# A change to a kernel

A Trainium2 kernel in raw Bass. Each change is traced through the code before it is run; then its result is given, and at the end why.

## The inputs

From the reference program:

~~~python
kernel_name = 'mk_conv_seq_d2_conv_nchw256_r2_a0c261'
~~~

The reference program's inputs, by name, type and shape:

~~~text
x: float32 [8, 128, 64, 64]
L0_conv_sa_wq: float32 [128, 128]
L0_conv_sa_wk: float32 [128, 128]
L0_conv_sa_wv: float32 [128, 128]
L0_conv_sa_wf: float32 [128, 128]
L0_conv_sa_bf: float32 [128]
L0_conv_ca_wq: float32 [128, 128]
L0_conv_ca_wk: float32 [128, 128]
L0_conv_ca_wv: float32 [128, 128]
L0_conv_ca_wf: float32 [128, 128]
L0_conv_ca_bf: float32 [128]
L0_conv_ln_self_g: float32 [128]
L0_conv_ln_self_b: float32 [128]
L0_conv_ln_cross_g: float32 [128]
L0_conv_ln_cross_b: float32 [128]
L0_conv_ffn_w1: float32 [128, 512]
L0_conv_ffn_b1: float32 [512]
L0_conv_ffn_w2: float32 [512, 128]
L0_conv_ffn_b2: float32 [128]
L0_conv_ln_out_g: float32 [128]
L0_conv_ln_out_b: float32 [128]
L1_conv_weight: float32 [128, 128, 3, 3]
L1_conv_gamma: float32 [128]
L1_conv_beta: float32 [128]
~~~

## The kernel

This version passes the check below. Parts that the changes do not touch are left out, as marked.

~~~python
from contextlib import ExitStack
from collections import namedtuple
import concourse.bass as bass
from concourse import mybir
ALU = mybir.AluOpType
ACT = mybir.ActivationFunctionType
AX = mybir.AxisListType
F32 = mybir.dt.float32
F16 = mybir.dt.float16
BF16 = mybir.dt.bfloat16
IMAGES, C, H, W = 8, 128, 64, 64
WIN = 8
TOK = WIN * WIN
HEADS = 8
DH = C // HEADS
STRIPS = H // WIN
ALL = IMAGES * STRIPS
SW = WIN * W
PAIRS = SW // (2 * TOK)
DOWN = 4
LH = H // DOWN
LT = LH * LH
LPAIRS = LT // (2 * TOK)
STRIDE = WIN // DOWN
KP = LH - STRIDE + WIN
KR = KP * WIN
DF = 512
FB = DF // C
VC = 34
MAP = W + 2
TAPS = 9
EPS = 1e-5
QS = DH ** -0.5
CHUNK = 1024
CHUNKS = H * W // CHUNK
RING = 4
LAG = 16
LOW_AFTER = 20
Unit = namedtuple("Unit", "kind no seq at pairs b slot first")
SELF = dict(load=-10.3, q=-7.8, q_hi=-7.6, q_lo=-7.45, q_move=-7.0, k=-6.8, k_hi=-6.6, k_lo=-6.45, k_move=-6.0,
            v=-5.8, v_hi=-5.6, v_lo=-5.45, v_move=-5.0, turn=4.16, turned=4.24, resid=5.2, project=6.2,
            stats=6.5, rstd=6.55, apply=6.9, spread=7.56, spread_out=7.66, store=8.0, pool=8.6)
CROSS = dict(load=-10.3, q=-7.8, q_hi=-7.6, q_lo=-7.45, q_move=-7.0, k_take=-6.9, k_move=-6.0, v_fetch=-5.0,
# ... lines 44 to 47 left out
LOW = dict(make_low=-9.6, q=-8.8, q_hi=-8.65, q_lo=-8.5, q_move=-8.0, k=-7.6, k_hi=-7.4, k_lo=-7.25, k_move=-6.8,
# ... lines 49 to 52 left out
LAST_CONV = dict(conv=15.6, conv_take=15.9, conv_stats=16.2)
def units_in_order():
    row = []
# ... lines 56 to 59 left out
    at, main, first, lows = 0, 0, 0, []
    for kind, no in kinds:
        if lows and at >= lows[0][1]:
            image = lows.pop(0)[0]
            row.append(Unit("low", image, len(row), at, LPAIRS, 2, 0, first))
            at, first = at + LPAIRS, first + LPAIRS
        row.append(Unit(kind, no, len(row), at, PAIRS, main % 2, main % RING, first))
        if kind == "self" and no % STRIPS == STRIPS - 1:
            lows.append((no // STRIPS, at + LOW_AFTER))
        at, main, first = at + PAIRS, main + 1, first + PAIRS
    return row
def stages_in_order(units):
    row = []
    for u in units:
        offsets = {"self": SELF, "cross": CROSS, "low": LOW}[u.kind]
        strip = u.no % STRIPS
        for stage, after in offsets.items():
            if not stage.startswith("conv"):
                row.append((u.at + after, stage, u, None))
            elif strip:
                row.append((u.at + after, stage, u, u.no - 1))
        if u.kind == "cross" and strip == STRIPS - 1:
            for stage, after in LAST_CONV.items():
                row.append((u.at + after, stage, u, u.no))
        for k in range(u.pairs):
            row.append((u.at + k - 1.0, "scores", u, k))
            row.append((u.at + k - 0.98, "exp", u, k))
            row.append((u.at + k - 0.96, "prob_lo", u, k))
            row.append((u.at + k - 1.95, "rough", u, k))
            row.append((u.at + k + 0.5, "weigh", u, k))
    row.sort(key=lambda r: r[0])
    return [r[1:] for r in row]
def attention_conv(nc, x, wq, wk, wv, wf, bias_rows, columns, w1, w2, convw, consts, out):
    units = units_in_order()
    order = stages_in_order(units)
    def numbered(*stages):
        found = {}
        for stage, u, what in order:
            if stage in stages:
                found[stage, u.seq, what] = len(found) + 1
        return found
    proj_no = numbered("q", "k", "v", "kk0", "kk1", "vv0", "vv1")
    turn_no = numbered("turn", "spread", "out")
    hid_no = numbered("h0", "h1", "h2", "h3", "conv")
    y_no = numbered("project")
    qmove_no = numbered("q_move")
# ... lines 106 to 126 left out
        for name, of in (("turn", before_turn), ("spread", before_spread), ("resid", before_resid)):
# ... lines 128 to 140 left out
    for u in units:
        if u.kind != "low":
            in_slot[u.seq] = last.get(("x", u.slot))
            last["x", u.slot] = u
    def pair_no(u, k):
        return u.first + k + 1
    def last_pair(u):
        return u.first + u.pairs
    def walk(stages):
        for stage, u, what in order:
            if stage in stages:
                if what is None:
                    stages[stage](u)
                else:
                    stages[stage](u, what)
    with ExitStack() as ctx:
        def sb(name, shape, dt=F32):
            return ctx.enter_context(nc.sbuf_tensor(name, shape, dt))
        def bank(name):
            return ctx.enter_context(nc.psum_tensor(name, [128, 512], F32))
        def sem(name):
            return ctx.enter_context(nc.semaphore(name))
        self_out = nc.dram_tensor("self_out", (ALL, C, SW), F32, kind="Internal").ap()
        ffn_out = nc.dram_tensor("ffn_out", (IMAGES, C, H * W), F32, kind="Internal").ap()
        values_out = nc.dram_tensor("values_out", (IMAGES, 2, KR, 2 * 4 * PAIRS * VC), F16, kind="Internal").ap()
# ... lines 166 to 168 left out
        columns_sb = sb("columns_sb", [128, 8 + FB])
        gain, shift = columns_sb[:, 0:3], columns_sb[:, 3:6]
        b1_sb, bn_sb = columns_sb[:, 6:6 + FB], columns_sb[:, 6 + FB:8 + FB]
        consts_sb = sb("consts_sb", [128, 128 + 8])
        ident, half_neg, eps = consts_sb[:, 0:128], consts_sb[:, 128:132], consts_sb[:, 132:136]
        convs = sb("convs", [128, TAPS, C], BF16)
        identb = sb("identb", [128, 128], BF16)
        ones2 = sb("ones2", [128, 128], F16)
        brow = sb("brow", [128, 3, PAIRS, C], F16)
        brow_f = sb("brow_f", [1, 3 * C])
        brow_hi = sb("brow_hi", [1, 3 * C], F16)
        brow_lo = sb("brow_lo", [1, 3 * C], F16)
        xin = sb("xin", [128, RING, SW])
        xlow = sb("xlow", [128, LT])
        q_flat = sb("q_flat", [128, 2, 2, PAIRS * TOK], F16)
        k_flat = sb("k_flat", [128, 2, 2, TOK, PAIRS], F16)
        q_flat_low = sb("q_flat_low", [128, 2, 2, LPAIRS * TOK], F16)
        k_flat_low = sb("k_flat_low", [128, 2, 2, TOK, LPAIRS], F16)
        v_flat = sb("v_flat", [128, 2, 4 * PAIRS, VC], F16)
        v_flat_low = sb("v_flat_low", [128, 2, 4 * LPAIRS, VC], F16)
        qs = [sb(f"qs{b}", [128, HEADS, PAIRS, TOK], F16) for b in range(2)]
        qs += [sb("qs2", [128, HEADS, LPAIRS, TOK], F16)]
        ks = [sb(f"ks{b}", [128, HEADS, 2, TOK, PAIRS], F16) for b in range(2)]
        ks += [sb("ks2", [128, HEADS, 2, TOK, LPAIRS], F16)]
        vb = [sb(f"vb{b}", [128, 2, 2, 4 * PAIRS, VC], F16) for b in range(2)]
        vb += [sb("vb2", [128, 2, 2, 4 * LPAIRS, VC], F16)]
        negmax = sb("negmax", [128, 2, 8], BF16)
        prob = sb("prob", [128, 2, 512])
        prob_hi = sb("prob_hi", [128, 2, 512], F16)
        prob_lo = sb("prob_lo", [128, 2, 512], F16)
        rden = sb("rden", [128, 2, 4, 2])
        onorm = sb("onorm", [128, 2, PAIRS, C])
        oT = sb("oT", [128, SW])
        stats = sb("stats", [128, PAIRS, 6])
        mv = sb("mv", [128, PAIRS, 2])
        vareps = sb("vareps", [128, PAIRS])
        rstd = sb("rstd", [128, PAIRS])
        xn = sb("xn", [128, SW])
        stats2 = sb("stats2", [128, PAIRS, 6])
# ... lines 208 to 216 left out
        kvx = sb("kvx", [128, 2, PAIRS, LH * WIN])
        k_image = sb("k_image", [128, 2, 2, 2, PAIRS, KR], F16)
        v_image = sb("v_image", [128, 2, 2, 4 * PAIRS, VC], F16)
        xf = sb("xf", [128, 2, SW])
        hid = sb("hid", [128, 2, SW])
        x2 = sb("x2", [128, 2, SW])
        smap = sb("smap", [128, MAP, MAP], BF16)
        yconv = sb("yconv", [128, IMAGES * H * W], F16)
        ystats = sb("ystats", [128, ALL, 6])
        bnv = sb("bnv", [128, 8])
        def rows_of(t):
            return t.rearrange("p a t -> p (a t)")
        lastx = [rows_of(xin[:, 0:2, :]), rows_of(xin[:, 2:4, :]), rows_of(hid[:, :, :]), rows_of(prob[:, :, :])]
        lasty = [onorm[:, :, :, :].rearrange("p a b t -> p (a b t)"), rows_of(x2[:, :, :])]
        ps_proj, ps_hid, ps_max, ps_s, ps_o, ps_t, ps_y, ps_y2 = (
            bank(n) for n in ("ps_proj", "ps_hid", "ps_max", "ps_s", "ps_o", "ps_t", "ps_y", "ps_y2"))
        s_setup = sem("s_setup")
        s_bias = sem("s_bias")
# ... lines 235 to 241 left out
        s_q_moved = [sem(f"s_q_moved{b}") for b in range(3)]
        s_k_moved = [sem(f"s_k_moved{b}") for b in range(3)]
        s_v_moved = [sem(f"s_v_moved{b}") for b in range(3)]
        s_v_kept = sem("s_v_kept")
# ... lines 246 to 248 left out
        s_proj_hi = sem("s_proj_hi")
        s_proj_lo = sem("s_proj_lo")
        s_k_taken = sem("s_k_taken")
        s_k_image = sem("s_k_image")
# ... lines 253 to 289 left out
        def which(u):
            return 1 if u.kind == "cross" else 0
        def tokens_of(u):
            return xlow[:, :] if u.kind == "low" else xin[:, u.slot, :]
        def flat_q(u):
            return q_flat_low if u.kind == "low" else q_flat
        def flat_k(u):
            return k_flat_low if u.kind == "low" else k_flat
        def flat_v(u):
            return v_flat_low if u.kind == "low" else v_flat
        def image_of(u):
            return u.no if u.kind == "low" else u.no // STRIPS
# ... lines 302 to 309 left out
        setup_loads += [(rows_of(hid[:, :, :])[:, 0:TAPS * C - 1024], convw[:, 1024:TAPS * C])]
        setup_loads += [(wf_sb[64 * h2:64 * h2 + 64, :, :], wf[h2].rearrange("m r n -> r m n")) for h2 in range(2)]
        setup_loads += [(w1_sb[:, :], w1), (w2_sb[:, :, :], w2.rearrange("(b f) n -> f b n", b=FB))]
        @block.sync
        def _(sp):
# ... lines 315 to 317 left out
            def setup_bias():
                sp.wait_ge(s_prep_v, 3)
                for part, src in ((0, brow_hi), (1, brow_lo)):
                    for p in range(PAIRS):
                        sp.dma_start(brow[part:part + 1, :, p, :], src[:, :].rearrange("p (a c) -> p a c", a=3)
                                     ).then_inc(s_brow, 16)
            def load(u):
                if in_slot[u.seq] is not None:
                    sp.wait_ge(s_resid, resid_no["resid", in_slot[u.seq].seq, None])
                if u.kind == "self":
                    sp.dma_start(xin[:, u.slot, :], x[u.no, :, :]).then_inc(s_xin[u.slot], 16)
                else:
                    sp.wait_ge(s_stored[u.no % 2], 16 * (u.no // 2 + 1))
                    sp.dma_start(xin[:, u.slot, :], self_out[u.no, :, :]).then_inc(s_xin[u.slot], 16)
            def move_q(u):
                sp.wait_ge(s_proj_lo, proj_no["q", u.seq, None])
                if same_b[u.seq] is not None:
                    sp.wait_ge(s_s, last_pair(same_b[u.seq]))
                for a in range(2):
                    for w in range(2):
                        for b in range(2):
                            r = 64 * a + 32 * w + 16 * b
                            sp.dma_start(qs[u.b][r:r + 16, :, :, :].rearrange("d h p t -> d h (p t)"),
                                         flat_q(u)[:, w, b, :]).then_inc(s_q_moved[u.b], 16)
            def move_k(u):
                if u.kind == "cross":
                    sp.wait_ge(s_k_taken, u.no + 1)
                else:
                    sp.wait_ge(s_proj_lo, proj_no["k", u.seq, None])
                if same_b[u.seq] is not None:
                    sp.wait_ge(s_s, last_pair(same_b[u.seq]))
                for a in range(2):
                    for w in range(2):
                        for b in range(2):
                            r = 64 * a + 32 * w + 16 * b
                            sp.dma_start(ks[u.b][r:r + 16, :, w, :, :].rearrange("d h t p -> d h (t p)"),
                                         flat_k(u)[:, a, w, :, :].rearrange("c t p -> c (t p)")
                                         ).then_inc(s_k_moved[u.b], 16)
            def move_v(u):
                sp.wait_ge(s_proj_lo, proj_no["v", u.seq, None])
                if same_b[u.seq] is not None:
                    sp.wait_ge(s_pv, last_pair(same_b[u.seq]))
                for w in range(2):
                    r = slice(64 * w, 64 * w + 64)
                    sp.dma_start(vb[u.b][r, w, :, :, :].rearrange("k a j c -> k (a j c)"),
                                 flat_v(u)[r, :, :, :].rearrange("k a j c -> k (a j c)")
                                 ).then_inc(s_v_moved[u.b], 16)
            def keep_v(u):
                sp.wait_ge(s_proj_lo, proj_no["vv1", u.seq, None])
                for w in range(2):
                    src = v_image[:, w, :, :, :].rearrange("k a j c -> k (a j c)")
                    sp.dma_start(values_out[u.no, w, 0:128, :], src).then_inc(s_v_kept, 16)
                    sp.dma_start(values_out[u.no, w, 128:KR, :], src[0:KR - 128, :]).then_inc(s_v_kept, 16)
            def fetch_v(u):
                sp.wait_ge(s_v_kept, 64 * (image_of(u) + 1))
                if same_b[u.seq] is not None:
                    sp.wait_ge(s_pv, last_pair(same_b[u.seq]))
                top = STRIDE * (u.no % STRIPS) * WIN
                for w in range(2):
                    sp.dma_start(vb[u.b][64 * w:64 * w + 64, w, :, :, :].rearrange("k a j c -> k (a j c)"),
                                 values_out[image_of(u), w, top:top + TOK, :]).then_inc(s_v_moved[u.b], 16)
            def store(u):
                sp.wait_ge(s_t_taken, turn_no["spread", u.seq, None])
                sp.dma_start(self_out[u.no, :, :], xa[:, u.no % 2, :]).then_inc(s_stored[u.no % 2], 16)
            def store_out(u):
                sp.wait_ge(s_t_taken, turn_no["out", u.seq, None])
                top = (u.no % STRIPS) * SW
                sp.dma_start(ffn_out[image_of(u), :, top:top + SW], x2[:, u.no % 2, :]
                             ).then_inc(s_x2_stored[u.no % 2], 16)
# ... lines 387 to 389 left out
            def chunk(dram, image, q):
                return dram[image, :, q * CHUNK:(q + 1) * CHUNK]
# ... lines 392 to 404 left out
            def last_store(image, q):
                sp.wait_ge(s_sum, image * CHUNKS + q + 1)
                sp.dma_start(chunk(out, image, q), lastx[q]).then_inc(s_last_out[q], 16)
# ... lines 408 to 420 left out
        def _(pe):
            mm = nc.tensor.matmul
            def project(u, w, stage):
                n = u.pairs * TOK
                src = tokens_of(u).rearrange("c (p w t) -> c w p t", w=2, t=TOK)
                for win in range(2):
                    done = mm(ps_proj[:, win * n:(win + 1) * n], w, src[:, win, :, :], start=True, stop=True,
                              skip_group_check=True)
                done.then_inc(s_proj, 1)
            def proj_free(stage, u):
                if proj_no[stage, u.seq, None] > 1:
                    pe.wait_ge(s_proj_lo, proj_no[stage, u.seq, None] - 1)
            def project_q(u):
                if u.kind == "low":
                    pe.wait_ge(s_xlow, u.no + 1)
                else:
                    pe.wait_ge(s_xin[u.slot], 16 * sum(w.kind != "low" and w.slot == u.slot
                                                       for w in units[:u.seq + 1]))
                proj_free("q", u)
                project(u, wq_sb[:, which(u), :], "q")
            def project_k(u):
                proj_free("k", u)
                project(u, wk_sb[:, 0, :], "k")
            def project_v(u):
                proj_free("v", u)
                src = tokens_of(u)
                for p in range(u.pairs):
                    done = mm(ps_proj[:, C * p:C * p + C], src[:, C * p:C * p + C], wv_sb[:, 0, :],
                              start=True, stop=True, skip_group_check=True)
                done.then_inc(s_proj, 1)
            def image_keys(u, win):
                if win == 0:
                    pe.wait_ge(s_kvx, u.no + 1)
                proj_free(f"kk{win}", u)
                mm(ps_proj[:, :], wk_sb[:, 1, :], kvx[:, win, :, :].rearrange("c p t -> c (p t)"), start=True,
                   stop=True, skip_group_check=True).then_inc(s_proj, 1)
            def image_values(u, half):
                proj_free(f"vv{half}", u)
                for win in range(2):
                    for p in range(2):
                        at = C * (2 * win + p)
                        done = mm(ps_proj[:, at:at + C], kvx[:, win, 2 * half + p, :],
                                  wv_sb[:, 1, :], start=True, stop=True, skip_group_check=True)
                done.then_inc(s_proj, 1)
            def rough_scores(u, k):
                if k == 0:
                    pe.wait_ge(s_q_moved[u.b], 128 * moves[u.seq])
                    pe.wait_ge(s_k_moved[u.b], 128 * moves[u.seq])
                if pair_no(u, k) > 1:
                    pe.wait_ge(s_neg, pair_no(u, k) - 1)
                for h in range(HEADS):
                    j, h2 = h // 2, h % 2
                    done = mm(ps_max[64 * h2:64 * h2 + 64, 128 * j:128 * j + 128], qs[u.b][:, h, k, :],
                              ks[u.b][:, h, :, :, k].rearrange("p w t -> p (w t)"), start=True, stop=True,
                              skip_group_check=True)
                done.then_inc(s_max, 1)
            def scores(u, k):
                if pair_no(u, k) > 1:
                    pe.wait_ge(s_exp, pair_no(u, k) - 1)
                for h in range(HEADS):
                    mm(ps_s[:, TOK * h:TOK * h + TOK], ks[u.b][:, h, :, :, k].rearrange("p w t -> p (w t)"),
                       qs[u.b][:, h, k, :], start=(h == 0), stop=False, skip_group_check=True)
                pe.wait_ge(s_neg, pair_no(u, k))
                for j in range(4):
                    for win in range(2):
                        done = mm(ps_s[64 * win:64 * win + 64, 128 * j:128 * j + 128],
                                  negmax[:, pair_no(u, k) % 2, 2 * j + win:2 * j + win + 1].to_broadcast([128, TOK]),
                                  identb[:, :], start=False, stop=True, skip_group_check=True)
                done.then_inc(s_s, 1)
            def weigh(u, k):
                if k == 0:
                    pe.wait_ge(s_v_moved[u.b], 32 * moves[u.seq])
                pe.wait_ge(s_prob, pair_no(u, k))
                if pair_no(u, k) > 1:
                    pe.wait_ge(s_on, pair_no(u, k) - 1)
                for j in range(4):
                    for n, (pp, part) in enumerate(((prob_hi, 0), (prob_lo, 0), (prob_hi, 1))):
                        done = mm(ps_o[:, 2 * VC * j:2 * VC * j + 2 * VC].rearrange("p (w c) -> p w c", w=2),
                                  pp[:, pair_no(u, k) % 2, 128 * j:128 * j + 128], vb[u.b][:, :, part, 4 * k + j, :],
                                  start=(j == 0 and n == 0), stop=(n == 2), skip_group_check=True)
                done.then_inc(s_pv, 1)
            def turn_free(stage, u):
                if turn_no[stage, u.seq, None] > 1:
                    pe.wait_ge(s_t_taken, turn_no[stage, u.seq, None] - 1)
            def turn_heads(u):
                pe.wait_ge(s_on, last_pair(u))
                turn_free("turn", u)
                for p in range(u.pairs):
                    done = mm(ps_t[:, C * p:C * p + C], onorm[:, u.seq % 2, p, :], ident[:, :], is_transpose=True,
                              start=True, stop=True, skip_group_check=True)
                done.then_inc(s_t, 1)
            def residual(ps, pairs, src, bias):
                for p in range(pairs):
                    mm(ps[:, C * p:C * p + C], src[:, C * p:C * p + C], ident[:, :], is_transpose=True,
                       start=(p == 0), stop=False, skip_group_check=True)
                return mm(ps[:, 0:C * pairs], ones2[:, :], brow[:, bias, 0:pairs, :].rearrange("p a c -> p (a c)"),
                          start=False, stop=False, skip_group_check=True)
            def attention_residual(u):
                if before_resid[u.seq] is not None:
                    pe.wait_ge(s_xn, xn_done[before_resid[u.seq].seq])
                residual(ps_y, u.pairs, tokens_of(u), which(u)).then_inc(s_resid, 1)
            def project_out(u):
                pe.wait_ge(s_t_taken, turn_no["turn", u.seq, None])
                for p in range(u.pairs):
                    done = mm(ps_y[:, C * p:C * p + C], oT[:, C * p:C * p + C], wf_sb[:, which(u), :],
                              start=False, stop=True, skip_group_check=True)
                done.then_inc(s_y, 1)
            def spread(u):
                turn_free("spread", u)
                for p in range(u.pairs):
                    pe.wait_ge(s_xn, xn_done[u.seq] - u.pairs + p + 1)
                    done = mm(ps_t[:, C * p:C * p + C], xn[:, C * p:C * p + C], ident[:, :], is_transpose=True,
                              start=True, stop=True, skip_group_check=True)
                done.then_inc(s_t, 1)
            def hid_free(n):
                if n > 1:
                    pe.wait_ge(s_hid_taken, n - 1)
            def hidden(u, b):
                if b == 0:
                    pe.wait_ge(s_t_taken, turn_no["spread", u.seq, None])
                hid_free(hid_no[f"h{b}", u.seq, None])
                mm(ps_hid[:, :], w1_sb[:, C * b:C * b + C], xf[:, u.no % 2, :], start=True, stop=True,
                   skip_group_check=True).then_inc(s_hid, 1)
            def ffn_residual(u):
                if u.no:
                    pe.wait_ge(s_xn2, PAIRS * u.no)
                residual(ps_y2, PAIRS, xf[:, u.no % 2, :], 2)
            def ffn_out_part(u, b):
                pe.wait_ge(s_hid_taken, hid_no[f"h{b}", u.seq, None])
                for p in range(PAIRS):
                    done = mm(ps_y2[:, C * p:C * p + C], hid[:, b % 2, C * p:C * p + C], w2_sb[:, b, :],
                              start=False, stop=(b == FB - 1), skip_group_check=True)
                done.then_inc(s_f, 1)
            def turn_out(u):
                turn_free("out", u)
                for p in range(PAIRS):
                    pe.wait_ge(s_xn2, PAIRS * u.no + p + 1)
                    done = mm(ps_t[:, C * p:C * p + C], xn2[:, C * p:C * p + C], ident[:, :], is_transpose=True,
                              start=True, stop=True, skip_group_check=True)
                done.then_inc(s_t, 1)
            def conv(u, strip):
                pe.wait_ge(s_t_taken, out_turn[u.no])
                hid_free(conv_hid[strip])
                top = strip % STRIPS * WIN
                for t in range(TAPS):
                    dy, dx = t // 3, t % 3
                    done = mm(ps_hid[:, :].rearrange("p (r w) -> p r w", r=WIN), convs[:, t, :],
                              smap[:, top + dy:top + dy + WIN, dx:dx + W],
                              start=(t == 0), stop=(t == TAPS - 1), skip_group_check=True)
                done.then_inc(s_hid, 1)
            pe.wait_ge(s_setup, 16 * len(setup_loads))
# ... lines 572 to 575 left out
            walk({"q": project_q, "k": project_k, "v": project_v, "rough": rough_scores, "scores": scores,
                  "weigh": weigh, "turn": turn_heads, "resid": attention_residual, "project": project_out,
                  "spread": spread, "h0": lambda u: hidden(u, 0), "h1": lambda u: hidden(u, 1),
                  "h2": lambda u: hidden(u, 2), "h3": lambda u: hidden(u, 3), "resid2": ffn_residual,
                  "f0": lambda u: ffn_out_part(u, 0), "f1": lambda u: ffn_out_part(u, 1),
                  "f2": lambda u: ffn_out_part(u, 2), "f3": lambda u: ffn_out_part(u, 3), "out": turn_out,
                  "conv": conv, "kk0": lambda u: image_keys(u, 0), "kk1": lambda u: image_keys(u, 1),
                  "vv0": lambda u: image_values(u, 0), "vv1": lambda u: image_values(u, 1)})
        @block.scalar
        def _(act):
            activation = nc.scalar.activation
            def q_hi(u):
                act.wait_ge(s_proj, proj_no["q", u.seq, None])
                if before_q[u.seq] is not None:
                    act.wait_ge(s_q_moved[before_q[u.seq].b], 128 * moves[before_q[u.seq].seq])
                n = 2 * u.pairs * TOK
                activation(flat_q(u)[:, :, 0, :], ps_proj[:, 0:n].rearrange("c (w t) -> c w t", w=2), ACT.Identity,
                           scale=QS).then_inc(s_proj_hi, 1)
            def k_hi(u):
                act.wait_ge(s_proj, proj_no["k", u.seq, None])
                if before_k[u.seq] is not None:
                    act.wait_ge(s_k_moved[before_k[u.seq].b], 128 * moves[before_k[u.seq].seq])
                n = 2 * u.pairs * TOK
                activation(flat_k(u)[:, 0, :, :, :].rearrange("c w t p -> c w p t"),
                           ps_proj[:, 0:n].rearrange("c (w p t) -> c w p t", w=2, t=TOK), ACT.Identity
                           ).then_inc(s_proj_hi, 1)
            def v_hi(u):
                act.wait_ge(s_proj, proj_no["v", u.seq, None])
                if u.kind == "self" and before_v[u.seq] is not None:
                    act.wait_ge(s_v_moved[before_v[u.seq].b], 32 * moves[before_v[u.seq].seq])
                n = u.pairs * C
                activation(flat_v(u)[:, 0, :, 0:32], ps_proj[:, 0:n].rearrange("k (j d) -> k j d", d=32), ACT.Identity
                           ).then_inc(s_proj_hi, 1)
            def kk_hi(u, win):
                act.wait_ge(s_proj, proj_no[f"kk{win}", u.seq, None])
                if win == 0 and u.no >= 2:
                    act.wait_ge(s_k_taken, STRIPS * (u.no - 1))
                activation(k_image[:, u.no % 2, 0, win, :, 0:128], ps_proj[:, :].rearrange("c (p t) -> c p t", p=PAIRS),
                           ACT.Identity).then_inc(s_proj_hi, 1)
            def vv_hi(u, half):
                act.wait_ge(s_proj, proj_no[f"vv{half}", u.seq, None])
                if half == 0 and u.no:
                    act.wait_ge(s_v_kept, 64 * u.no)
                activation(v_image[:, :, 0, 8 * half:8 * half + 8, 0:32],
                           ps_proj[:, :].rearrange("k (w j d) -> k w j d", w=2, d=32), ACT.Identity
                           ).then_inc(s_proj_hi, 1)
            def exponentials(u, k):
                act.wait_ge(s_s, pair_no(u, k))
                activation(prob[:, pair_no(u, k) % 2, :], ps_s[:, :], ACT.Exp)
                activation(prob_hi[:, pair_no(u, k) % 2, :], ps_s[:, :], ACT.Exp).then_inc(s_exp, 1)
            def take_turned(u):
                act.wait_ge(s_t, turn_no["turn", u.seq, None])
                if y_no["project", u.seq, None] > 1:
                    act.wait_ge(s_y, y_no["project", u.seq, None] - 1)
                n = u.pairs * C
                src = ps_t[:, 0:n].rearrange("p (a h t) -> p a h t", h=2, t=TOK)
                to = oT[:, 0:n].rearrange("p (a w t) -> p a w t", w=2, t=TOK)
                for win in range(2):
                    for h2 in range(2):
                        done = activation(to[64 * h2:64 * h2 + 64, :, win, :], src[64 * win:64 * win + 64, :, h2, :],
                                          ACT.Identity)
                done.then_inc(s_t_taken, 1)
            def take_spread(u):
# ... lines 639 to 652 left out
                m = which(u)
                activation(to, ps_t[:, 0:u.pairs * C], ACT.Identity, bias=shift[:, m:m + 1],
                           scale=gain[:, m:m + 1]).then_inc(s_t_taken, 1)
            def take_hidden(u, b):
                act.wait_ge(s_hid, hid_no[f"h{b}", u.seq, None])
                if FB * u.no + b >= 2:
                    act.wait_ge(s_f, FB * u.no + b - 1)
                activation(hid[:, b % 2, :], ps_hid[:, :], ACT.Relu, bias=b1_sb[:, b:b + 1]).then_inc(s_hid_taken, 1)
            def take_out(u):
# ... lines 662 to 664 left out
                src = ps_t[:, :].rearrange("p (v r w) -> p v r w", v=WIN, r=WIN)
                activation(x2[:, u.no % 2, :].rearrange("p (r v w) -> p v r w", r=WIN, v=WIN), src, ACT.Identity,
                           bias=shift[:, 2:3], scale=gain[:, 2:3])
                strip = u.no % STRIPS
# ... lines 669 to 673 left out
            def take_conv(u, strip):
                act.wait_ge(s_hid, conv_hid[strip])
                activation(yconv[:, strip * SW:strip * SW + SW], ps_hid[:, :], ACT.Identity).then_inc(s_hid_taken, 1)
            for to, src in setup_loads[1::2]:
                act.dma_start(to, src).then_inc(s_setup, 16)
# ... lines 679 to 696 left out
            for n in range(IMAGES * CHUNKS):
                if n >= 2:
                    act.wait_ge(s_sum, n - 1)
                activation(lasty[n % 2], yconv[:, n * CHUNK:n * CHUNK + CHUNK], ACT.Identity,
                           bias=bnv[:, 6:7], scale=bnv[:, 4:5]).then_inc(s_affine, 1)
        @block.vector
        def _(dve):
            v = nc.vector
            def q_lo(u):
                dve.wait_ge(s_proj_hi, proj_no["q", u.seq, None])
                n = 2 * u.pairs * TOK
                v.scalar_tensor_tensor(out=flat_q(u)[:, :, 1, :], in0=ps_proj[:, 0:n].rearrange("c (w t) -> c w t", w=2),
                                       scalar=QS, in1=flat_q(u)[:, :, 0, :], op0=ALU.mult, op1=ALU.subtract
                                       ).then_inc(s_proj_lo, 1)
            def k_lo(u):
                dve.wait_ge(s_proj_hi, proj_no["k", u.seq, None])
                n = 2 * u.pairs * TOK
                v.tensor_tensor(flat_k(u)[:, 1, :, :, :].rearrange("c w t p -> c w p t"),
                                ps_proj[:, 0:n].rearrange("c (w p t) -> c w p t", w=2, t=TOK),
                                flat_k(u)[:, 0, :, :, :].rearrange("c w t p -> c w p t"), ALU.subtract
                                ).then_inc(s_proj_lo, 1)
            def v_lo(u):
                dve.wait_ge(s_proj_hi, proj_no["v", u.seq, None])
                n = u.pairs * C
                v.tensor_tensor(flat_v(u)[:, 1, :, 0:32], ps_proj[:, 0:n].rearrange("k (j d) -> k j d", d=32),
                                flat_v(u)[:, 0, :, 0:32], ALU.subtract).then_inc(s_proj_lo, 1)
            def kk_lo(u, win):
                dve.wait_ge(s_proj_hi, proj_no[f"kk{win}", u.seq, None])
                v.tensor_tensor(k_image[:, u.no % 2, 1, win, :, 0:128],
                                ps_proj[:, :].rearrange("c (p t) -> c p t", p=PAIRS),
                                k_image[:, u.no % 2, 0, win, :, 0:128], ALU.subtract).then_inc(s_proj_lo, 1)
            def vv_lo(u, half):
                dve.wait_ge(s_proj_hi, proj_no[f"vv{half}", u.seq, None])
                v.tensor_tensor(v_image[:, :, 1, 8 * half:8 * half + 8, 0:32],
                                ps_proj[:, :].rearrange("k (w j d) -> k w j d", w=2, d=32),
                                v_image[:, :, 0, 8 * half:8 * half + 8, 0:32], ALU.subtract).then_inc(s_proj_lo, 1)
            def maxima(u, k):
                dve.wait_ge(s_max, pair_no(u, k))
                v.tensor_reduce(negmax[:, pair_no(u, k) % 2, :], ps_max[:, :].rearrange("p (a t) -> p a t", t=TOK), AX.X,
                                ALU.max, negate=True).then_inc(s_neg, 1)
            def normalise(u, k):
                dve.wait_ge(s_pv, pair_no(u, k))
                blocks = ps_o[:, 0:8 * VC].rearrange("p (j w c) -> p j w c", j=4, w=2)
                r2 = rden[:, pair_no(u, k) % 2, :, :]
                v.reciprocal(r2, blocks[:, :, :, 32]).then_inc(s_rden, 1)
                dve.wait_ge(s_rden, pair_no(u, k))
                for h2 in range(2):
                    r = slice(64 * h2, 64 * h2 + 64)
                    done = v.tensor_tensor(
                        onorm[r, u.seq % 2, k, :].rearrange("p (w j d) -> p j w d", w=2, j=4),
                        blocks[r, :, :, DH * h2:DH * h2 + DH],
                        r2[r, :, :].unsqueeze(3).to_broadcast([64, 4, 2, DH]), ALU.mult)
                done.then_inc(s_on, 1)
            def stats_of(u):
                n = y_no["project", u.seq, None]
                dve.wait_ge(s_y, n)
                for p in range(u.pairs):
                    done = v.bn_stats(stats[:, p, :], ps_y[:, C * p:C * p + C])
                done.then_inc(s_stats, 1)
                dve.wait_ge(s_stats, n)
                for p in range(u.pairs):
                    done = v.bn_aggr(mv[:, p, :], stats[:, p, :])
                done.then_inc(s_mv, 1)
            def apply_to(u):
                if before_spread[u.seq] is not None:
                    dve.wait_ge(s_t, turn_no["spread", before_spread[u.seq].seq, None])
                dve.wait_ge(s_rstd, y_no["project", u.seq, None])
                for p in range(u.pairs):
                    v.tensor_scalar(xn[:, C * p:C * p + C], ps_y[:, C * p:C * p + C], mv[:, p, 0:1],
                                    rstd[:, p:p + 1], ALU.subtract, ALU.mult).then_inc(s_xn, 1)
            def stats2_of(u):
                dve.wait_ge(s_f, FB * u.no + FB)
                for p in range(PAIRS):
                    done = v.bn_stats(stats2[:, p, :], ps_y2[:, C * p:C * p + C])
                done.then_inc(s_stats2, 1)
                dve.wait_ge(s_stats2, u.no + 1)
                for p in range(PAIRS):
                    done = v.bn_aggr(mv2[:, p, :], stats2[:, p, :])
                done.then_inc(s_mv2, 1)
            def apply2_to(u):
                if u.no:
                    dve.wait_ge(s_t, out_turn[u.no - 1])
                dve.wait_ge(s_rstd2, u.no + 1)
                for p in range(PAIRS):
                    v.tensor_scalar(xn2[:, C * p:C * p + C], ps_y2[:, C * p:C * p + C], mv2[:, p, 0:1],
                                    rstd2[:, p:p + 1], ALU.subtract, ALU.mult).then_inc(s_xn2, 1)
            def pool(u):
                dve.wait_ge(s_t_taken, turn_no["spread", u.seq, None])
                if u.no:
                    dve.wait_ge(s_pooled, u.no)
                v.tensor_reduce(colsum[:, :], xa[:, u.no % 2, :].rearrange("p (a f) -> p a f", f=DOWN), AX.X,
                                ALU.add).then_inc(s_colsum, 1)
                dve.wait_ge(s_colsum, u.no + 1)
                if u.no % STRIPS == 0 and u.no:
                    dve.wait_ge(s_xlow, u.no // STRIPS)
                v.tensor_reduce(low_sum[:, u.no % STRIPS, :].rearrange("p (w c) -> p w c", c=2),
                                colsum[:, :].rearrange("p (w r c) -> p w c r", r=DOWN, c=2), AX.X,
                                ALU.add).then_inc(s_pooled, 1)
            def make_low(u):
                dve.wait_ge(s_pooled, u.no * STRIPS + STRIPS)
                if u.no:
                    dve.wait_ge(s_resid, resid_no["resid", units_by["low", u.no - 1].seq, None])
                q = LH // WIN
                for wi in range(q):
                    done = v.tensor_scalar(
                        xlow[:, :].rearrange("p (a b s t) -> p a b s t", a=q, b=q, s=4)[:, wi, :, :, :],
                        low_sum[:, 4 * wi:4 * wi + 4, :].rearrange("p s (b t) -> p b s t", b=q),
                        1.0 / (DOWN * DOWN), None, ALU.mult)
                done.then_inc(s_xlow, 1)
# ... lines 806 to 817 left out
                                src[:, q * wi + wj, :, :, r, :])
                done.then_inc(s_kv0, 1)
                dve.wait_ge(s_kv0, u.no + 1)
                v.tensor_copy(kvpad[:, 0:LH, LH:KP], kvpad[:, 0:LH, 0:KP - LH]).then_inc(s_kv, 1)
            def conv_stats(u, strip):
                dve.wait_ge(s_hid_taken, conv_hid[strip])
                v.bn_stats(ystats[:, strip, :], yconv[:, strip * SW:strip * SW + SW]).then_inc(s_ystats, 1)
            dve.wait_ge(s_bias, 16)
            v.tensor_copy(brow_hi[:, :], brow_f[:, :]).then_inc(s_prep_v, 1)
            dve.wait_ge(s_prep_v, 1)
            v.memset(brow[:, :, :, :], 0.0)
            v.memset(ones2[:, :], 0.0).then_inc(s_prep_v, 1)
            dve.wait_ge(s_prep_v, 2)
            v.memset(ones2[0:2, :], 1.0)
            v.tensor_tensor(brow_lo[:, :], brow_f[:, :], brow_hi[:, :], ALU.subtract).then_inc(s_prep_v, 1)
            for b in range(3):
                v.memset(ks[b][:, :, :, :, :], 0.0)
            dve.wait_ge(s_setup, 16 * len(setup_loads))
            v.tensor_copy(identb[:, :], ident[:, :]).then_inc(s_prep_v, 1)
            dve.wait_ge(s_prep_v, 4)
            dve.wait_ge(s_prep_g, 2)
            walk({"q_lo": q_lo, "k_lo": k_lo, "v_lo": v_lo, "rough": maxima, "weigh": normalise, "stats": stats_of,
                  "apply": apply_to, "stats2": stats2_of, "apply2": apply2_to, "pool": pool, "make_low": make_low,
                  "pad": pad_low, "conv_stats": conv_stats, "kk0_lo": lambda u: kk_lo(u, 0),
                  "kk1_lo": lambda u: kk_lo(u, 1), "vv0_lo": lambda u: vv_lo(u, 0),
                  "vv1_lo": lambda u: vv_lo(u, 1)})
            dve.wait_ge(s_ystats, ALL)
            v.bn_aggr(bnv[:, 0:2], ystats[:, :, :].rearrange("p a b -> p (a b)")).then_inc(s_bn, 1)
            dve.wait_ge(s_bnr, 2)
            v.tensor_tensor(bnv[:, 4:5], bnv[:, 3:4], bn_sb[:, 0:1], ALU.mult).then_inc(s_bnab, 1)
            dve.wait_ge(s_bnab, 1)
            v.tensor_tensor(bnv[:, 5:6], bnv[:, 0:1], bnv[:, 4:5], ALU.mult).then_inc(s_bnab, 1)
            dve.wait_ge(s_bnab, 2)
            v.tensor_tensor(bnv[:, 6:7], bn_sb[:, 1:2], bnv[:, 5:6], ALU.subtract).then_inc(s_bnab, 1)
            for n in range(IMAGES * CHUNKS):
                q = n % CHUNKS
# ... lines 854 to 857 left out
        def _(pool):
            g = nc.gpsimd
            def inv_sqrt(var, var_eps, to, pairs, count, mv_done, var_done, rstd_done):
                pool.wait_ge(mv_done, count)
                g.tensor_tensor(var_eps[:, 0:pairs], var[:, 0:pairs, 1], eps[:, 0:pairs], ALU.add
                                ).then_inc(var_done, 1)
                pool.wait_ge(var_done, count)
                g.tensor_tensor(to[:, 0:pairs], var_eps[:, 0:pairs], half_neg[:, 0:pairs], ALU.pow
                                ).then_inc(rstd_done, 1)
            def split_prob(u, k):
                pool.wait_ge(s_exp, pair_no(u, k))
                i = pair_no(u, k) % 2
                g.tensor_tensor(prob_lo[:, i, :], prob[:, i, :], prob_hi[:, i, :], ALU.subtract).then_inc(s_prob, 1)
            def rstd_of(u):
                inv_sqrt(mv, vareps, rstd, u.pairs, y_no["project", u.seq, None], s_mv, s_var, s_rstd)
            def rstd2_of(u):
                inv_sqrt(mv2, vareps2, rstd2, PAIRS, u.no + 1, s_mv2, s_var2, s_rstd2)
            def expand(u):
                pool.wait_ge(s_kv, u.no + 1)
                if u.no:
                    pool.wait_ge(s_proj, proj_no["vv1", units_by["low", u.no - 1].seq, None])
                for win in range(2):
                    for p in range(PAIRS):
                        left = STRIDE * (2 * p + win)
                        done = g.tensor_copy(kvx[:, win, p, :].rearrange("c (r t) -> c r t", r=LH),
                                             kvpad[:, :, left:left + WIN])
                done.then_inc(s_kvx, 1)
            def wrap_keys(u):
                pool.wait_ge(s_proj_lo, proj_no["kk1", u.seq, None])
                k = k_image[:, u.no % 2, :, :, :, :].rearrange("c a w p t -> c (a w p) t")
                g.tensor_copy(k[:, :, 128:KR], k[:, :, 0:KR - 128]).then_inc(s_k_image, 1)
            def take_keys(u):
                pool.wait_ge(s_k_image, image_of(u) + 1)
                if before_k[u.seq] is not None:
                    pool.wait_ge(s_k_moved[before_k[u.seq].b], 128 * moves[before_k[u.seq].seq])
                top = STRIDE * (u.no % STRIPS) * WIN
                k = k_image[:, image_of(u) % 2, :, :, :, top:top + TOK]
                g.tensor_copy(k_flat[:, :, :, :, :].rearrange("c a w t p -> c (a w) p t"),
                              k.rearrange("c a w p t -> c (a w) p t")).then_inc(s_k_taken, 1)
            g.memset(smap[:, :, :], 0.0)
            for t in (v_image, vb[0], vb[1], vb[2]):
                g.memset(t[:, :, :, :, :], 0.0)
            for t in (v_flat, v_flat_low):
                last_set = g.memset(t[:, :, :, :], 0.0)
            last_set.then_inc(s_prep_g, 1)
            pool.wait_ge(s_prep_g, 1)
            g.memset(v_image[:, :, 0, :, 32:33], 1.0)
            g.memset(v_flat[:, 0, :, 32:33], 1.0)
            g.memset(v_flat_low[:, 0, :, 32:33], 1.0).then_inc(s_prep_g, 1)
            pool.wait_ge(s_setup, 16 * len(setup_loads))
            walk({"prob_lo": split_prob, "rstd": rstd_of, "rstd2": rstd2_of, "expand": expand, "k_wrap": wrap_keys,
                  "k_take": take_keys})
            pool.wait_ge(s_bn, 1)
# ... lines 911 to 913 left out
def kernel(**inputs):
# ... lines 915 to 919 left out
    both = lambda name: np.stack([L0["sa_" + name], L0["ca_" + name]])
    by_dim = lambda w: w.reshape(2, C, HEADS, DH).transpose(0, 1, 3, 2).reshape(2, C, C)
    consts = np.zeros((128, 136), np.float32)
    consts[:, 0:128] = np.eye(128)
    consts[:, 128:132] = -0.5
    consts[:, 132:136] = EPS
    arrays = {
        "x": a["x"].reshape(IMAGES, C, STRIPS, WIN, W // WIN, WIN).transpose(0, 2, 1, 4, 3, 5
                                                                             ).reshape(IMAGES * STRIPS, C, SW),
        "wq": by_dim(both("wq")), "wk": by_dim(both("wk")), "wv": both("wv"),
        "wf": both("wf").reshape(2, HEADS // 2, 2, DH, C).transpose(2, 0, 1, 3, 4).reshape(2, 2, C // 2, C),
        "bias_rows": np.stack([L0["sa_bf"], L0["ca_bf"], L0["ffn_b2"]]).reshape(1, 3 * C),
        "columns": np.concatenate([
# ... lines 933 to 939 left out
    }
    nc = bacc.Bacc("TRN2", target_bir_lowering=False, num_devices=1)
    maps, args = {}, {}
    for name, t in arrays.items():
        t = np.ascontiguousarray(t)
        maps["in_" + name] = t
        args[name] = nc.dram_tensor("in_" + name, t.shape, F32, kind="ExternalInput").ap()
    out = nc.dram_tensor("out_0", (IMAGES, C, H * W), F32, kind="ExternalOutput").ap()
# ... lines 948 to 951 left out
~~~

## The check

Each version is built for the chip and then run in the instruction-level simulator with its race detector on. The run must end, and the outputs must be finite and agree with the reference within bounds. A version can fail by a data race, a semaphore race, a deadlock, NaN or inf, wrong values, a read of memory that it has not written, or a refusal by the build. The simulator fills memory that was never written with NaN and refuses most reads of bytes that still belong to an earlier tile.

## Change 1, to the kernel above

~~~diff
--- before.py
+++ after.py
@@ -181,15 +181,15 @@
         xin = sb("xin", [128, RING, SW])
         xlow = sb("xlow", [128, LT])
         q_flat = sb("q_flat", [128, 2, 2, PAIRS * TOK], F16)
-        k_flat = sb("k_flat", [128, 2, 2, TOK, PAIRS], F16)
+        k_flat = sb("k_flat", [128, 2, 2, PAIRS * TOK], F16)
         q_flat_low = sb("q_flat_low", [128, 2, 2, LPAIRS * TOK], F16)
-        k_flat_low = sb("k_flat_low", [128, 2, 2, TOK, LPAIRS], F16)
+        k_flat_low = sb("k_flat_low", [128, 2, 2, LPAIRS * TOK], F16)
         v_flat = sb("v_flat", [128, 2, 4 * PAIRS, VC], F16)
         v_flat_low = sb("v_flat_low", [128, 2, 4 * LPAIRS, VC], F16)
         qs = [sb(f"qs{b}", [128, HEADS, PAIRS, TOK], F16) for b in range(2)]
         qs += [sb("qs2", [128, HEADS, LPAIRS, TOK], F16)]
-        ks = [sb(f"ks{b}", [128, HEADS, 2, TOK, PAIRS], F16) for b in range(2)]
-        ks += [sb("ks2", [128, HEADS, 2, TOK, LPAIRS], F16)]
+        ks = [sb(f"ks{b}", [128, HEADS, PAIRS, TOK], F16) for b in range(2)]
+        ks += [sb("ks2", [128, HEADS, LPAIRS, TOK], F16)]
         vb = [sb(f"vb{b}", [128, 2, 2, 4 * PAIRS, VC], F16) for b in range(2)]
         vb += [sb("vb2", [128, 2, 2, 4 * LPAIRS, VC], F16)]
         negmax = sb("negmax", [128, 2, 8], BF16)
@@ -336,7 +336,7 @@
                 for a in range(2):
                     for w in range(2):
                         for b in range(2):
-                            r = 64 * a + 32 * w + 16 * b
+                            r = 64 * w + 32 * a + 16 * b
                             sp.dma_start(qs[u.b][r:r + 16, :, :, :].rearrange("d h p t -> d h (p t)"),
                                          flat_q(u)[:, w, b, :]).then_inc(s_q_moved[u.b], 16)
             def move_k(u):
@@ -349,10 +349,9 @@
                 for a in range(2):
                     for w in range(2):
                         for b in range(2):
-                            r = 64 * a + 32 * w + 16 * b
-                            sp.dma_start(ks[u.b][r:r + 16, :, w, :, :].rearrange("d h t p -> d h (t p)"),
-                                         flat_k(u)[:, a, w, :, :].rearrange("c t p -> c (t p)")
-                                         ).then_inc(s_k_moved[u.b], 16)
+                            r = 64 * w + 32 * a + 16 * b
+                            sp.dma_start(ks[u.b][r:r + 16, :, :, :].rearrange("d h p t -> d h (p t)"),
+                                         flat_k(u)[:, a, w, :]).then_inc(s_k_moved[u.b], 16)
             def move_v(u):
                 sp.wait_ge(s_proj_lo, proj_no["v", u.seq, None])
                 if same_b[u.seq] is not None:
@@ -469,23 +468,26 @@
                 if pair_no(u, k) > 1:
                     pe.wait_ge(s_neg, pair_no(u, k) - 1)
                 for h in range(HEADS):
-                    j, h2 = h // 2, h % 2
-                    done = mm(ps_max[64 * h2:64 * h2 + 64, 128 * j:128 * j + 128], qs[u.b][:, h, k, :],
-                              ks[u.b][:, h, :, :, k].rearrange("p w t -> p (w t)"), start=True, stop=True,
-                              skip_group_check=True)
+                    for win in range(2):
+                        r = slice(64 * win, 64 * win + 64)
+                        done = mm(ps_max[r, TOK * h:TOK * h + TOK], qs[u.b][r, h, k, :], ks[u.b][r, h, k, :],
+                                  start=True, stop=True, skip_group_check=True)
                 done.then_inc(s_max, 1)
             def scores(u, k):
                 if pair_no(u, k) > 1:
                     pe.wait_ge(s_exp, pair_no(u, k) - 1)
                 for h in range(HEADS):
-                    mm(ps_s[:, TOK * h:TOK * h + TOK], ks[u.b][:, h, :, :, k].rearrange("p w t -> p (w t)"),
-                       qs[u.b][:, h, k, :], start=(h == 0), stop=False, skip_group_check=True)
+                    for win in range(2):
+                        r = slice(64 * win, 64 * win + 64)
+                        mm(ps_s[r, TOK * h:TOK * h + TOK], ks[u.b][r, h, k, :], qs[u.b][r, h, k, :],
+                           start=(h == 0), stop=False, skip_group_check=True)
                 pe.wait_ge(s_neg, pair_no(u, k))
-                for j in range(4):
+                for h in range(HEADS):
                     for win in range(2):
-                        done = mm(ps_s[64 * win:64 * win + 64, 128 * j:128 * j + 128],
-                                  negmax[:, pair_no(u, k) % 2, 2 * j + win:2 * j + win + 1].to_broadcast([128, TOK]),
-                                  identb[:, :], start=False, stop=True, skip_group_check=True)
+                        r = slice(64 * win, 64 * win + 64)
+                        done = mm(ps_s[r, TOK * h:TOK * h + TOK],
+                                  negmax[r, pair_no(u, k) % 2, h:h + 1].to_broadcast([64, TOK]),
+                                  identb[r, r], start=False, stop=True, skip_group_check=True)
                 done.then_inc(s_s, 1)
             def weigh(u, k):
                 if k == 0:
@@ -596,8 +598,7 @@
                 if before_k[u.seq] is not None:
                     act.wait_ge(s_k_moved[before_k[u.seq].b], 128 * moves[before_k[u.seq].seq])
                 n = 2 * u.pairs * TOK
-                activation(flat_k(u)[:, 0, :, :, :].rearrange("c w t p -> c w p t"),
-                           ps_proj[:, 0:n].rearrange("c (w p t) -> c w p t", w=2, t=TOK), ACT.Identity
+                activation(flat_k(u)[:, 0, :, :], ps_proj[:, 0:n].rearrange("c (w t) -> c w t", w=2), ACT.Identity
                            ).then_inc(s_proj_hi, 1)
             def v_hi(u):
                 act.wait_ge(s_proj, proj_no["v", u.seq, None])
@@ -711,10 +712,8 @@
             def k_lo(u):
                 dve.wait_ge(s_proj_hi, proj_no["k", u.seq, None])
                 n = 2 * u.pairs * TOK
-                v.tensor_tensor(flat_k(u)[:, 1, :, :, :].rearrange("c w t p -> c w p t"),
-                                ps_proj[:, 0:n].rearrange("c (w p t) -> c w p t", w=2, t=TOK),
-                                flat_k(u)[:, 0, :, :, :].rearrange("c w t p -> c w p t"), ALU.subtract
-                                ).then_inc(s_proj_lo, 1)
+                v.tensor_tensor(flat_k(u)[:, 1, :, :], ps_proj[:, 0:n].rearrange("c (w t) -> c w t", w=2),
+                                flat_k(u)[:, 0, :, :], ALU.subtract).then_inc(s_proj_lo, 1)
             def v_lo(u):
                 dve.wait_ge(s_proj_hi, proj_no["v", u.seq, None])
                 n = u.pairs * C
@@ -830,8 +829,6 @@
             dve.wait_ge(s_prep_v, 2)
             v.memset(ones2[0:2, :], 1.0)
             v.tensor_tensor(brow_lo[:, :], brow_f[:, :], brow_hi[:, :], ALU.subtract).then_inc(s_prep_v, 1)
-            for b in range(3):
-                v.memset(ks[b][:, :, :, :, :], 0.0)
             dve.wait_ge(s_setup, 16 * len(setup_loads))
             v.tensor_copy(identb[:, :], ident[:, :]).then_inc(s_prep_v, 1)
             dve.wait_ge(s_prep_v, 4)
@@ -892,7 +889,7 @@
                     pool.wait_ge(s_k_moved[before_k[u.seq].b], 128 * moves[before_k[u.seq].seq])
                 top = STRIDE * (u.no % STRIPS) * WIN
                 k = k_image[:, image_of(u) % 2, :, :, :, top:top + TOK]
-                g.tensor_copy(k_flat[:, :, :, :, :].rearrange("c a w t p -> c (a w) p t"),
+                g.tensor_copy(k_flat[:, :, :, :].rearrange("c a w (p t) -> c (a w) p t", t=TOK),
                               k.rearrange("c a w p t -> c (a w) p t")).then_inc(s_k_taken, 1)
             g.memset(smap[:, :, :], 0.0)
             for t in (v_image, vb[0], vb[1], vb[2]):
~~~

### Trace

Step 1. The diff, hunk by hunk.
- Declarations: `k_flat` and `k_flat_low` become `[128, 2, 2, pairs*TOK]`. `ks0..2` lose the window axis and become `[128, HEADS, pairs, TOK]`.
- `move_q`: destination row `r = 64*w + 32*a + 16*b`.
- `move_k`: same row rule, whole `ks` row block as destination, source `flat_k(u)[:, a, w, :]`; semaphore `s_k_moved`.
- `rough_scores`: 16 matmuls of 64 rows into `ps_max[r, 64h..]`.
- `scores`: 16 score matmuls and 16 maximum matmuls of 64 rows into `ps_s`, reading `negmax[r, ., h]` and `identb[r, r]`.
- `k_hi`, `k_lo`: the transposed views go.
- DVE set-up: the memset of `ks[b]` goes.
- `take_keys`: the `k_flat` view changes.

Step 2. Sizes. PAIRS = 512/128 = 4, and LPAIRS = 256/128 = 2. A `ks0` partition held 8\*2\*64\*4\*2 = 8192 bytes and now holds 4096. `k_flat` keeps 2\*2\*256\*2 = 2048 bytes. Space only shrinks.

Step 3. Do `k_hi` and `k_lo` address the right elements? `project` writes `ps_proj[:, win*n:(win+1)*n]` with order (p t) inside a window, n = 256. The view `"c (w t) -> c w t"` with w=2 over 512 columns gives [128, 2, 256], equal to `flat_k(u)[:, 0, :, :]`. For low, 256 columns give [128, 2, 128], equal to `k_flat_low`. `k_lo` subtracts over the same indices. It has one PSUM input and one SBUF input, within the limit that the Trainium skill's PSUM page sets for VectorE.

Step 4. `take_keys`: the destination `"c a w (p t) -> c (a w) p t"` is [128, 4, 4, 64]. The source `k_image[:, i, :, :, :, top:top+TOK]` regrouped is also [128, 4, 4, 64]. The largest top is 2\*7\*8 = 112, ending at 176 = KR (KP = 16-2+8 = 22, times 8). Both operands are SBUF, so GpSimd may take them.

Step 5. Row coverage, since the zeroing is gone: is some byte of `ks` read before it is written? With w, a, b in 0..1 the starts are 0, 16, 32, 48, 64, 80, 96, 112. Each DMA fills 16 rows by 8 heads by pairs\*TOK: 16\*8\*256 = 32768 elements, against the source's 128\*256 = 32768. Every byte of `ks` is written. PE waits `s_k_moved[u.b]` for 128\*moves, and 8 DMAs of 16 still give 128. The zeros served a window axis that no longer exists, so nothing reads them.

Step 6. Does the removed memset take a wait with it? It carried no increment. `s_prep_v` still reaches 3 before `brow` moves and 4 after `identb`. The first `move_k` now has no earlier writer of `ks` to be ordered with. PE's set-up waits lie partly in omitted lines, and `identb`'s producer and increment are untouched.

Step 7. Row meaning. At r = 64w+32a+16b, `qs` holds part b of q and `ks` holds part a of k, both for window w. Summing 64 rows gives (k_hi+k_lo)(q_hi+q_lo) over 16 dims for one window. Channel order d\*HEADS+h, from `by_dim`, splits identically for both destinations. The four product terms remain.

Step 8. `rough_scores`: for h=0, win=0 the output is `ps_max[0:64, 0:64]`; for h=3, win=1 it is `ps_max[64:128, 192:256]`; the last is `ps_max[64:128, 448:512]`. Lhs [64, 64] is queries and rhs [64, 64] is keys. Partition 64win+tq and block h hold that window's scores for head h. All 512 columns on 128 partitions are written. `maxima` reduces `"p (a t)"` with t=64, so `negmax[64win+tq, ., h]` is its negated maximum.

Step 9. `scores`: the output `ps_s[64win+tk, 64h+tq]` matches the previous layout, (w t) on partitions and TOK\*h on columns. The addition has lhsT `negmax[r, i, h:h+1]` broadcast to [64, 64] and rhs `identb[r, r]`, a 64 by 64 identity. It yields `negmax[64win+n, ., h]` at column 64h+n for every key row, which is the matching query. Unchanged `weigh` then takes 128 columns as (h2, tq) with `vb` still block diagonal.

Step 10. Does `start=(h == 0)` twice in one bank destroy a sum? Win 0 covers quadrants 0 and 1; win 1 covers quadrants 2 and 3. The Trainium skill's PSUM page says that a first matmul clears the bits of the whole bank only on the quadrants written, so win 1's start leaves win 0's h=0 bits. Heads 1..7 find clear bits and overwrite, even though the previous pair set them, because h=0 cleared them in each half. The additions have start=False and find set bits everywhere, so they accumulate.

Step 11. Row tiles are new here: rows 0 and 64 both write `ps_s`, and both write `ps_max`. Is this a PSUM collision? The skill's PSUM page measured a collision for different row tiles in one bank and quadrant. It also quotes a vendor statement about the whole bank, while stating that different column tiles may share a bank on disjoint partitions. Here row tile 64win always pairs with column tile 64win, so no quadrant of `ps_s` or `ps_max` is reached from two row tiles. The broader quoted wording leaves some doubt. Operand starts 0 and 64 agree across lhs and rhs, and each tile is 64 by 64.

Step 12. Completion. `s_max` and `s_s` rise on the last win=1 matmul only. The skill's TensorE page says that matmuls start and complete in program order, so earlier win=0 writes are covered. `ps_max` reuse waits `s_neg` at pair-1, and `ps_s` reuse waits `s_exp` at pair-1. `negmax` slot n%2 is rewritten after rough n, issued at k-1.95, behind scores n-1 at k-2.0; slot n-2's reads are older still, also across units by the in-order PE walk.

Step 13. Reuse of `ks` and `k_flat`: `move_k` waits `s_s` for the last pair of `same_b`, which covers rough and exact reads. `k_hi` and `take_keys` wait for all 128 counts of the previous move.

Step 14. No fault was found. The riskiest access is the win=1 start in `ps_s` beside win 0's open group; it is closed by `r = slice(64 * win, 64 * win + 64)`, which keeps the quadrants apart. The expectation is a pass, with residual doubt over the row-tile rule.

Verdict before the run: it passes the check (chance of passing: 90 in 100).

### Result

The version passed the check. It also gave the right result on a Trainium2 chip.

## Why change 1 passed

A near version failed with a data race:

~~~text
PsumBankConflict: PSUM bank conflict (core 0): PE WRITE(ps_max) and the earlier PE WRITE(ps_max) both use PSUM bank 2, partitions 0-31, and nothing orders them: the earlier instruction is PE instruction #13 and engine PE is only synchronized with PE instructions through #10. PSUM collision: two Tensor Engine matmuls from different row tiles (stationary operands at SBUF partitions 0 and 64, tiling mode 64x64) write the same PSUM bank quadrant (partitions 0-63 and 0-63) without ordering. The PE array runs different row tiles of one tiling mode concurrently; on trn2 this is NRT error 1004 (PSUM_COLLISION) at 4 or more fp32 columns per matmul and silently wrong sums at 1-2 columns.
[cut]
~~~

From that version to this one:

~~~diff
--- before.py
+++ after.py
@@ -469,9 +469,8 @@
                     pe.wait_ge(s_neg, pair_no(u, k) - 1)
                 for h in range(HEADS):
-                    j, h2 = h // 2, h % 2
                     for win in range(2):
-                        r, at = slice(64 * win, 64 * win + 64), 128 * j + 64 * win
-                        done = mm(ps_max[64 * h2:64 * h2 + 64, at:at + 64], qs[u.b][r, h, k, :],
-                                  ks[u.b][r, h, k, :], start=True, stop=True, skip_group_check=True)
+                        r = slice(64 * win, 64 * win + 64)
+                        done = mm(ps_max[r, TOK * h:TOK * h + TOK], qs[u.b][r, h, k, :], ks[u.b][r, h, k, :],
+                                  start=True, stop=True, skip_group_check=True)
                 done.then_inc(s_max, 1)
             def scores(u, k):
@@ -484,9 +483,10 @@
                            start=(h == 0), stop=False, skip_group_check=True)
                 pe.wait_ge(s_neg, pair_no(u, k))
-                for j in range(4):
+                for h in range(HEADS):
                     for win in range(2):
-                        done = mm(ps_s[64 * win:64 * win + 64, 128 * j:128 * j + 128],
-                                  negmax[:, pair_no(u, k) % 2, 2 * j + win:2 * j + win + 1].to_broadcast([128, TOK]),
-                                  identb[:, :], start=False, stop=True, skip_group_check=True)
+                        r = slice(64 * win, 64 * win + 64)
+                        done = mm(ps_s[r, TOK * h:TOK * h + TOK],
+                                  negmax[r, pair_no(u, k) % 2, h:h + 1].to_broadcast([64, TOK]),
+                                  identb[r, r], start=False, stop=True, skip_group_check=True)
                 done.then_inc(s_s, 1)
             def weigh(u, k):
~~~

The easiest place to break was the new 64-row matmuls in `rough_scores`. With `qs[u.b][r, h, k, :]` as stationary operand, win 0 starts at SBUF partition 0 and win 1 at 64, so the two are different row tiles. The destination `ps_max[r, TOK * h:TOK * h + TOK]` uses the same `r`: win 0 writes partitions 0-63 and win 1 writes 64-127, so the row tiles share the bank but no quadrant.

The near version wrote `ps_max[64 * h2:64 * h2 + 64, at:at + 64]`. For h=0 both windows wrote partitions 0-63, at columns 0-63 and 64-127. The message reports this shape: stationary operands at partitions 0 and 64, tiling mode 64x64, both writes on partitions 0-63. The likely pair is one head's win 0 and win 1. Disjoint columns did not help.

The deciding rule, in the message and measured on the PSUM page, is that unordered writes from different row tiles of one tiling mode must not meet in a bank quadrant.

`scores` keeps the same pairing through `ps_s[r, ...]`. Its `start=(h == 0)` for win 1 clears bits only in the quadrants written, by the PSUM page, so win 0's sums survive.

The trace in hindsight. Step 11 decided it: row tile 64win always meets partitions 64win to 64win+63. Step 10 closed the second risk, the two starts in one bank. The sizes recount to 8192, 4096 and 2048 bytes, the largest `top` to 112 with KR = 176, and the eight move starts to 0 through 112.

Step 11 left a doubt over the vendor wording that bars different row tiles from a whole bank. The simulator's message states the rule per bank quadrant, and the correct chip result shows no harm here from two row tiles in different quadrants of one bank. It does not prove the wider wording void. Step 6 leaned on partly omitted set-up waits on PE.

To carry over. When a full-height matmul is split into row tiles, pair each stationary start partition with each output's partitions, and check that no two row tiles write the same PSUM bank quadrant unordered, even at disjoint columns. With one start per tile, check also that each start's quadrants hold no other open sum.
